# A change to a kernel

A Trainium2 kernel in Tile for eight cores. Each change is traced through the code before it is run; then its result is given, and at the end why.

## The inputs

From the reference program:

~~~python
kernel_name = 'mk_conv_preact_d2_conv_nhwc768_r2_c73782'
~~~

The reference program's inputs, by name, type and shape, before any split over the cores:

~~~text
x: bfloat16 [2, 48, 48, 384]
L0_conv_registers: bfloat16 [16, 384]
L0_conv_qkv_w: bfloat16 [1152, 384]
L0_conv_qkv_b: bfloat16 [1152]
L0_conv_out_w: bfloat16 [384, 384]
L0_conv_out_b: bfloat16 [384]
L1_conv_qkv_w: bfloat16 [1152, 384]
L1_conv_qkv_b: bfloat16 [1152]
L1_conv_proj_w: bfloat16 [384, 384]
L1_conv_proj_b: bfloat16 [384]
L1_conv_rel_pos_h: bfloat16 [63, 32]
L1_conv_rel_pos_w: bfloat16 [63, 32]
~~~

## The kernel

This version passes the check below. Parts that the changes do not touch are left out, as marked.

~~~python
import contextlib
import numpy as np
import ml_dtypes
from concourse import bass, mybir
BF = mybir.dt.bfloat16
F32 = mybir.dt.float32
I32 = mybir.dt.int32
ALU = mybir.AluOpType
AF = mybir.ActivationFunctionType
AX = mybir.AxisListType
C = 384
NH = 12
TOK = 576
NTOK = 2304
# ... lines 15 to 17 left out
KT = 118
# ... lines 19 to 31 left out
def _select_np():
    sel = np.zeros((128, 4, 9, 64), np.float32)
    for j in range(4):
        a_, b_, d = [32 * ((j + n) % 4) for n in (1, 2, 3)]
        def add(k, base, hi, col, val):
# ... lines 37 to 50 left out
def _blocks():
    out = []
    for rb in range(3):
        for cb in range(3):
            out.append((4 * rb, 16 * cb, 4 * rb, min(max(16 * cb - 3, 0), 26)))
    return out
def _mask_np():
    m = np.zeros((4, KT, NBLK, 2, 64), np.float32)
    for c in range(4):
        for bi, (qr, qc, kr, kc) in enumerate(_blocks()):
# ... lines 61 to 72 left out
def _group_np():
    ch = np.arange(C).reshape(3, 128).T
    g = (ch[:, :, None] // 12 == np.arange(32)).astype(np.float32)
    gt = np.zeros((128, C), np.float32)
    gt[:32] = np.arange(C)[None, :] // 12 == np.arange(32)[:, None]
    bm = (np.arange(128)[:, None] // 32 == np.arange(4)).astype(np.float32)
    return np.ascontiguousarray(np.concatenate([g.reshape(128, 96) / 12.0, gt, bm], 1))
def _blockones_np():
    p = np.arange(128) // 32
    same = p[:, None] == p[None, :]
    turned = (p[:, None] + 3) % 4 == p[None, :]
    return np.concatenate([np.eye(128), same, turned], 1).astype(ml_dtypes.bfloat16)
HEADROOM = 70.0
# ... lines 86 to 88 left out
ALLC = [list(range(8))]
def kernel(tc, ins, outs):
# ... lines 91 to 98 left out
    pid = nc.partition_id()
    with tc.sbuf_pool(name="flags", bufs=1) as fp:
        bad = fp.tile([1, 1], I32, name="bad")
        _forward(tc, ins, outs, consts, pid, bad, False)
        flag = nc.values_load(bad[:], min_val=0, max_val=128)
        with tc.If(flag > 0):
            _forward(tc, ins, outs, consts, pid, None, True)
def _forward(tc, ins, outs, consts, pid, bad, slow):
# ... lines 107 to 110 left out
    with contextlib.ExitStack() as st:
        E = mybir.EngineType
        per = st.enter_context(tc.sbuf_pool(name="per", bufs=1))
        l0 = contextlib.ExitStack()
        p0 = l0.enter_context(tc.sbuf_pool(name="p0", bufs=1))
        r0 = l0.enter_context(tc.sbuf_pool(name="r0", bufs=3))
        ps0 = l0.enter_context(tc.tile_pool(name="ps0", bufs=2, space=bass.MemoryType.PSUM))
        pools = {"p": ps0}
        def ps_s2():
            return ps0.tile([128, 1024], F32, name="T", tag="T")
        def ps_m():
            return pools["p"].tile([128, 512], F32, name="M", tag="M", bufs=4 if pools["p"] is ps0 else 2)
        idb = per.tile([128, 384], BF, name="idb")
        nc.sync.dma_start(out=idb[:], in_=consts["ident"][:, :])
# ... lines 125 to 133 stand in the diff
        xin = stage(1)[0:96]
        w0raw, w1raw = [stage(5), stage(4)], [stage(3), stage(2)]
        xh0 = p0.tile([72, 2, C], BF, name="xh0")
        xh1 = p0.tile([72, 2, C], BF, name="xh1")
        nc.sync.dma_start(
            out=xin, in_=xf[bass.ds(pid * TOK, TOK), :].rearrange("(t p) c -> p t c", p=96)
        )
        nc.sync.dma_start(
            out=xh0[:],
            in_=xf[bass.ds(((pid + 7) & 7) * TOK + 432, 144), :].rearrange("(t p) c -> p t c", p=72),
        )
        nc.sync.dma_start(
            out=xh1[:],
            in_=xf[bass.ds(((pid + 1) & 7) * TOK, 144), :].rearrange("(t p) c -> p t c", p=72),
        )
        def load_raw(eng, qkv, out, raw):
            src = ins[qkv][:, :].rearrange("(t p) c -> p t c", p=128)
            eng.dma_start(out=raw[0][:, 0:3, :], in_=src[:, 0:3, :])
            eng.dma_start(out=raw[0][:, 3:6, :], in_=src[:, 3:6, :])
            eng.dma_start(out=raw[1][:, 0:3, :], in_=src[:, 6:9, :])
            eng.dma_start(out=raw[1][:, 3:6, :], in_=ins[out][:, :].rearrange("(t p) c -> p t c", p=128))
        load_raw(nc.sync, "L0_conv_qkv_w", "L0_conv_out_w", w0raw)
        gall = per.tile([128, 484], F32, name="gall")
        nc.sync.dma_start(out=gall[:], in_=consts["group"][:, :])
        regs = p0.tile([16, C], BF, name="regs")
        nc.sync.dma_start(out=regs[:], in_=ins["L0_conv_registers"][:, :])
        braw = p0.tile([24, 128], BF, name="braw")
        for o, (k, n) in zip(
# ... lines 162 to 166 left out
        nc.sync.dma_start(
            out=mask[:], in_=consts["mask"][bass.ds((pid & 3) * KT, KT), :].rearrange("p (a b) -> p a b", a=NBLK)
        )
        rph = p0.tile([63, 2, 4, 32], BF, name="rph")
        for n, k in enumerate(("L1_conv_rel_pos_h", "L1_conv_rel_pos_w")):
            for j in range(4):
                nc.sync.dma_start(out=rph[:, n, j, :], in_=ins[k][:, :])
        ab = per.tile([128, 60, 128], BF, name="ab")
        ones = per.tile([1, 128], BF, name="ones")
# ... lines 176 to 183 left out
        sxc = ps_m()
# ... lines 185 to 189 left out
        for kt in range(3):
            cs = slice(kt * 128, kt * 128 + 128)
            for t in range(6):
                nc.tensor.transpose(sxb[kt][:, 144 + 96 * t : 240 + 96 * t], xin[:, t, cs], ident[:96, :96])
        for kt in range(3):
            cs = slice(kt * 128, kt * 128 + 128)
# ... lines 196 to 198 left out
        def pack_stats(bs, pool, tag, ncol):
# ... lines 200 to 204 left out
            nc.vector.tensor_tensor(p3[:, :, 1], mv[:, :, 0], mv[:, :, 0], ALU.mult)
            nc.vector.tensor_copy(p3[:, :, 0], mv[:, :, 0])
            nc.vector.tensor_tensor(p3[:, :, 1], p3[:, :, 1], mv[:, :, 1], ALU.add)
            return pay
        half = per.tile([128, 2], F32, name="half")
        nc.gpsimd.memset(half[:], 0.5)
        def root(v):
            nc.gpsimd.tensor_tensor(v, v, half[:, 0 : v.shape[1]], ALU.pow)
        eps_t = {}
# ... lines 214 to 220 stand in the diff
            )
            g = ps_m()
            for kt in range(3):
                nc.tensor.matmul(
                    g[0:32, 0:2], gall[:, 32 * kt : 32 * kt + 32], tot[:, 2 * kt : 2 * kt + 2],
                    start=kt == 0, stop=kt == 2,
                )
            g32 = pool.tile([32, 2], F32, name="g32" + tag)
            nc.vector.tensor_scalar(g32[:], g[0:32, 0:2], 0.25, None, ALU.mult)
            m, e2 = g32[:, 0:1], g32[:, 1:2]
            v = pool.tile([32, 2], F32, name="var" + tag)
            nc.vector.scalar_tensor_tensor(v[:, 0:1], m, m, e2, ALU.mult, ALU.subtract)
            nc.vector.tensor_scalar(v[:, 0:1], v[:, 0:1], 0.0, None, ALU.min)
            nc.scalar.activation(v[:, 0:1], v[:, 0:1], AF.Sqrt, scale=-1.0, bias=eps_t[eps][0:32, :])
            nc.vector.reciprocal(g32[:, 1:2], v[:, 0:1])
            if times_r:
# ... lines 237 to 250 stand in the diff
        for kt in range(3):
            for i in range(2):
                nc.vector.bn_stats(bs0[:, kt, i, :], sxb[kt][:, 144 + 288 * i : 432 + 288 * i])
        pay0 = pack_stats(bs0, p0, "0", 6)
        with tc.collective(replica_groups=ALLC, shared_outs=[st0[:]], sems=1) as cc:
            inc = cc.remote_dma_broadcast_einops(
                st0[:], pay0[:], remote_sem=cc.sems[0], repeat="R p f -> S p R f"
            )
            cc.wait_inc(cc.sems[0], inc, acquire=[st0[:]])
        for kt in range(3):
            nc.scalar.copy(xraw[:, kt, :], sxb[kt][:, 0:864])
        def load_wt(raw, dst, engs, kts=range(3)):
            for kt in kts:
# ... lines 264 to 269 left out
                engs[kt](dst[:, kt, :], sb[:, 0:1536])
        w0 = p0.tile([128, 3, 1536], BF, name="w0")
        load_wt(w0raw, w0, [nc.scalar.copy, nc.vector.tensor_copy, nc.scalar.copy])
        bias = per.tile([128, 24], F32, name="bias")
        bcol = per.tile([128, 24], BF, name="bcol")
        m = ps_m()
        mb = m[:].bitcast(BF)
        nc.tensor.transpose(mb[:, 0:24], braw[:], ident[:24, :24])
        nc.vector.tensor_copy(bias[:], mb[:, 0:24])
        nc.vector.tensor_copy(bcol[:], mb[:, 0:24])
        xn = p0.tile([128, 3, 880], BF, name="xn")
        m = ps_m()
        mb = m[:].bitcast(BF)
        for kt in range(3):
            nc.tensor.transpose(mb[:, 16 * kt : 16 * kt + 16], regs[:, kt * 128 : kt * 128 + 128], ident[:16, :16])
        nc.vector.tensor_copy(xn[:, :, 864:880], mb[:, 0:48].rearrange("p (a b) -> p a b", a=3))
        def bias_row(w, bv, bo, name):
            m = ps_m()
            for kt in range(3):
                nc.tensor.matmul(
                    m[0:1, 0:C], bcol[:, bv + kt : bv + kt + 1], w[:, kt, 1152:1536], start=kt == 0, stop=False
# ... lines 291 to 295 left out
            row = per.tile([1, C], BF, name=name)
            nc.vector.tensor_copy(row[:], m[0:1, 0:C])
            return row
        rs, nb = group_norm(st0, p0, "0", 1e-5, True)
        for kt in range(3):
            nc.vector.tensor_scalar(
                xn[:, kt, 0:864], xraw[:, kt, :], rs[:, kt : kt + 1], nb[:, kt : kt + 1], ALU.mult, ALU.add
            )
        kall = p0.tile([128, 3, 880], BF, name="kall")
        qall = p0.tile([128, 3, TOK], BF, name="qall")
        amx = p0.tile([128, 2, 3], F32, name="amx")
        def gather(dst, src, bi, eng):
            _, _, kr, kc = blocks[bi]
            for kt in range(3):
                s = src[:, kt, 0:864].rearrange("p (r c) -> p r c", c=48)[:, kr : kr + 10, kc : kc + 22]
                eng.tensor_copy(dst[:, kt, 0:220].rearrange("p (r c) -> p r c", c=22), s)
            eng.tensor_copy(dst[:, :, 220:236], src[:, :, 864:880])
        for hg in range(3):
            s = ps_s2()
            for c0, c1 in ((0, 512), (512, 880)):
                for kt in range(3):
                    nc.tensor.matmul(
                        s[:, c0:c1],
                        w0[:, kt, C + hg * 128 : C + hg * 128 + 128],
# ... lines 320 to 337 left out
            nc.scalar.activation(
# ... lines 339 to 341 left out
                bias=bias[:, hg : hg + 1],
# ... lines 343 to 361 left out
        xk = per.tile([128, 3, 18, 128], BF, name="xk")
        x1 = per.tile([128, 3, TOK + 2], BF, name="x1")
        xsend = p0.tile([128, 3, TOK], BF, name="xsend")
# ... lines 365 to 380 left out
        def q_of(j, hg, bi):
            qr, qc, _, _ = blocks[bi]
            q = qall[32 * j : 32 * j + 32, hg, :].rearrange("p (r c) -> p r c", c=48)
            return q[:, qr : qr + 4, qc : qc + 16]
        def l0_scores(bi, kblk):
            ps = []
# ... lines 387 to 407 left out
        def l0_scores_slow(bi, kblk):
# ... lines 409 to 418 left out
            ps = [r0.tile([KT, 2, 384], BF, name="p0t", tag="p0t", bufs=6) for _ in range(2)]
            for hg in range(3):
                for j in range(4):
                    qc = r0.tile([128, 64], BF, name="qcs", bufs=2)
                    P = slice(32 * j, 32 * j + 32)
# ... lines 424 to 439 left out
        def l0_v(vs, t, xblk):
# ... lines 441 to 449 left out
            eng = nc.vector.tensor_copy if t else nc.scalar.copy
# ... lines 451 to 477 left out
        def l0_out(bis, on):
# ... lines 479 to 486 left out
            for ot in range(3):
                for kt in range(3):
                    nc.tensor.matmul(
                        m[:, ot * 128 : ot * 128 + n],
                        w0[:, kt, 1152 + ot * 128 : 1280 + ot * 128],
# ... lines 492 to 495 left out
                nc.tensor.matmul(
                    m[:, ot * 128 : ot * 128 + n], ob0[:, ot * 128 : ot * 128 + 128], ones[:, 0:n], start=False, stop=True
                )
            for b2, bi in enumerate(bis):
                qr, qc, _, _ = blocks[bi]
# ... lines 501 to 503 left out
                nc.vector.tensor_tensor(
                    blk(x1[:, :, 0:TOK]), a.rearrange("p k (r c) -> p k r c", c=16), blk(xraw[:, :, 144:720]), ALU.add
                )
        w1 = per.tile([128, 3, 1536], BF, name="w1")
        ext = per.tile([128, 2, 96], BF, name="ext")
        rev = per.tile([128, 2, 64], BF, name="rev")
        exh = per.tile([128, 60], BF, name="exh")
        relb = per.tile([128, 2], F32, name="relb")
        def l1_consts_a():
            load_wt(w1raw, w1, [nc.scalar.copy] * 3)
            load_onehot(2)
            load_onehot(3)
        def l1_consts_t():
            m = ps_m()
# ... lines 518 to 524 left out
            for n in range(2):
                r = rev[:, n, 0:63]
                ap = bass.AP(r.tensor, r.offset + 62, [list(r.ap[0]), [-1, 63]])
                nc.vector.tensor_copy(ext[:, n, 32:95], ap)
                nc.vector.tensor_copy(ext[:, n, 0:32], rev[:, n, 62:63].to_broadcast([128, 32]))
            nc.vector.tensor_copy(exh[:, 0:59], ext[:, 0, bass.ds(36 - (pid & 3) * 12, 59)])
        def l1_consts_b():
            rq = p0.tile([128, 2, 64], BF, name="rq")
            nc.vector.tensor_tensor(rq[:, :, 0:63], rev[:, :, 0:63], rev[:, :, 0:63], ALU.mult)
            m = ps_m()
# ... lines 535 to 539 left out
            nc.vector.tensor_scalar(relb[:], relb[:], 4.0, 1e-30, ALU.mult, ALU.max)
            root(relb[:])
            nc.gpsimd.tensor_tensor(relb[:, 0:1], relb[:, 0:1], relb[:, 1:2], ALU.add)
        def l1_consts_ab(j):
            P = slice(32 * j, 32 * j + 32)
            a, b, d = [32 * ((j + n) % 4) for n in (1, 2, 3)]
            def win(s, n, off, w):
                return bass.AP(s.tensor, s.offset + off, [list(s.ap[0]), [1, n], [1, w]])
            def last(s, n, w):
                return bass.AP(s.tensor, s.offset + 47, [list(s.ap[0]), [1, n], [0, w]])
            eng = nc.gpsimd
            hs, ws = exh[P, :], ext[P, 1, :]
            eng.tensor_copy(ab[P, 0:12, 32 * j : 32 * j + 32], ident[P, P].unsqueeze(1).to_broadcast([32, 12, 32]))
            eng.tensor_tensor(ab[P, 0:12, a : a + 32], win(hs, 12, 0, 32), last(hs, 12, 32), ALU.subtract)
            eng.tensor_tensor(ab[P, 0:12, d + 2 : d + 17], win(hs, 12, 32, 15), last(hs, 12, 15), ALU.subtract)
            eng.tensor_tensor(ab[P, 12:60, b : b + 32], win(ws, 48, 0, 32), last(ws, 48, 32), ALU.subtract)
            eng.tensor_tensor(ab[P, 12:60, d + 17 : d + 32], win(ws, 48, 32, 15), last(ws, 48, 15), ALU.subtract)
        xblks = [r0.tile([128, 3, NK], BF, name="xblk", tag="xblk", bufs=NBLK) for _ in range(NBLK)]
        l1_consts_t()
        for bi in range(NBLK):
# ... lines 560 to 566 stand in the diff
                for kt in range(3):
                    nc.vector.tensor_copy(
                        xsend[:, i, 192 * kt : 192 * kt + 192].rearrange("p (b v j) -> p v b j", v=4, j=8),
                        x1[:, kt, t].rearrange("p (v b j) -> p v b j", v=4, j=8),
# ... lines 571 to 577 stand in the diff
            def stats_rows(i):
                for kt in range(3):
                    nc.vector.bn_stats(bs1[:, kt, i, :], x1[:, kt, 192 * i : 192 * i + 192])
            pss, outs_ = {}, []
            for bi in range(NBLK + 1):
                if bi < NBLK:
                    if bi + 1 < NBLK:
                        load_kblk(bi + 1)
# ... lines 586 to 592 left out
                if bi >= 1:
                    b = bi - 1
                    if b % 2 == 0:
                        o = ps_m()
# ... lines 597 to 605 left out
                    if b % 2 == 1 or b == NBLK - 1:
                        bis = (b - 1, b) if b % 2 else (b,)
                        outs_.append((bis, l0_norm(o, b // 2, 64 * len(bis))))
            l0_out(*outs_.pop())
            stats_rows(2)
            pay1 = pack_stats(bs1, per, "1", 7)
            nc.vector.tensor_reduce(pay1[:, 6:7], min0[:], AX.X, ALU.min)
            inc1 = cc.remote_dma_broadcast_einops(
                st1[:], pay1[:], remote_sem=cc.sems[3], repeat="R p f -> S p R f"
            )
# ... lines 616 to 624 stand in the diff
        r1 = st.enter_context(tc.sbuf_pool(name="r1", bufs=2))
        pools["p"] = st.enter_context(tc.tile_pool(name="pp", bufs=1, space=bass.MemoryType.PSUM))
        def ps_s():
# ... lines 628 to 639 stand in the diff
                tile_piece(R, i, nc.vector.tensor_copy)
        bq = p1.tile([128, 3], F32, name="bq")
        nc.vector.tensor_scalar(bq[:], bias[:, 12:15], SCALE, None, ALU.mult)
        wps = ps_m()
# ... lines 644 to 663 stand in the diff
        bqs = p1.tile([128, 3], F32, name="bqs")
        def halves(s):
            return s[:].rearrange("p (a b) -> p a b", a=2)[:, :, 0:288]
        def q_proj(hg):
            s = ps_s()
            for hh in (1, 0):
                w = 288 + 2 * hh
                for kt in range(3):
                    nc.tensor.matmul(
                        s[:, hh * 512 : hh * 512 + w],
                        w1[:, kt, hg * 128 : hg * 128 + 128],
                        x1[:, kt, hh * 288 : hh * 288 + w],
                        start=kt == 0,
                        stop=kt == 2,
                    )
            nc.vector.tensor_scalar(bqs[:, hg : hg + 1], s[:, 800:801], bq[:, hg : hg + 1], s[:, 801:802], ALU.add, ALU.add)
# ... lines 680 to 699 stand in the diff
                for kt in range(3):
                    nc.tensor.matmul(
                        ps[:, t0 * 128 : (t0 + w) * 128],
                        w1[:, kt, C + hg * 128 : C + hg * 128 + 128],
                        xk[:, kt, tt + t0 : tt + t0 + w, :],
                        start=kt == 0,
                        stop=kt == 2,
                    )
        def k_max(hg, i, sq, ps):
            w = sq.shape[1]
            for b0 in range(0, w, 512):
                b1 = min(w, b0 + 512)
                nc.tensor.matmul(ps[:, b0:b1], turned, sq[:, b0:b1], start=True, stop=True)
            nc.vector.tensor_reduce(km[:, hg, i : i + 1], ps[:, 0:w], AX.X, ALU.max)
        def k_shift(hg, n):
            v = p1.tile([128, 1], F32, name=f"v2{hg}")
            nc.vector.tensor_reduce(v[:], km[:, hg, 0:n], AX.X, ALU.max)
            if hg == 0:
                nc.scalar.activation(v[:], v[:], AF.Sqrt, bias=eps_t[1e-30][:])
                eng = nc.vector
            else:
                root(v[:])
                eng = nc.gpsimd
            eng.tensor_scalar(v[:], v[:], relb[:, 0:1], -1.02, ALU.add, ALU.mult)
# ... lines 724 to 737 stand in the diff
                for kt in range(3):
                    nc.tensor.matmul(
                        ps[:, i * 128 : i * 128 + 128],
                        xk[:, kt, tt, :],
                        w1[:, kt, 768 + hg * 128 : 896 + hg * 128],
                        start=kt == 0,
                        stop=kt == 2,
                    )
            pv = ps[:, 0 : n * 128].rearrange("p (t b e) -> p t b e", b=4, e=32)
            for pr in range(2):
                vd = v1[:, t0 : t0 + n, 2 * hg + pr, :].rearrange("p t (b e) -> p t b e", e=32)[:, :, 0:3:2, :]
                evac(vd, pv[:, :, 2 * pr : 2 * pr + 2, :])
        def rel_quarter(cq, spread=True):
            if spread:
                banks = [f()[:, 0:432] for f in (ps_m, ps_m, ps_o, ps_o)]
            else:
                banks = [t[:, o : o + 432] for t in (ps_s(), ps_s()) for o in (0, 512)]
            o4 = [b.rearrange("p (k r c) -> p k r c", k=3, r=12) for b in banks]
            Ps = [slice(32 * j, 32 * j + 32) for j in range(4)]
            q4 = [
                qT[P, :, :].rearrange("p k (r c) -> p k r c", c=48)[:, :, :, 12 * cq : 12 * cq + 12] for P in Ps
            ]
            for i in range(12):
                for j in range(4):
                    nc.tensor.matmul(
                        o4[j][:, :, i, :], ab[Ps[j], 11 - i, :], q4[j][:, :, i, :], start=i == 0, stop=False
                    )
            for cl in range(12):
                qw = 12 * cq + cl
                for j in range(4):
                    nc.tensor.matmul(
                        o4[j][:, :, :, cl], ab[Ps[j], 12 + 47 - qw, :], q4[j][:, :, :, cl],
                        start=False, stop=cl == 11,
                    )
            qa = qaug[:].rearrange("p (k j) (r c) -> p k j r c", j=4, c=48)
            for j in range(4):
                eng = nc.scalar.copy if j % 2 else nc.vector.tensor_copy
                eng(qa[:, :, j, :, 12 * cq : 12 * cq + 12], o4[j])
        qA = {}
        qB = p1.tile([128, 6, 9, 128], BF, name="qB")
        def sel_mm(out, pr, g, c0, c1):
            for s_ in range(2):
                h = 2 * pr + s_
# ... lines 781 to 804 stand in the diff
                for k in range(3):
                    sel_mm(ps[:, 128 * k : 128 * k + 128], pr, g0 + k, 448, 576)
# ... lines 807 to 847 stand in the diff
                for kt in range(3):
                    nc.tensor.matmul(
                        m[:, 2 * hg : 2 * hg + 2], w1[:, kt, 768 + 128 * hg : 896 + 128 * hg], x1[:, kt, TOK : TOK + 2],
                        start=kt == 0, stop=kt == 2,
                    )
            for hg in range(3):
                nc.vector.tensor_scalar(
                    bcol[:, 18 + hg : 19 + hg], m[:, 2 * hg : 2 * hg + 1], bias[:, 18 + hg : 19 + hg],
                    m[:, 2 * hg + 1 : 2 * hg + 2], ALU.add, ALU.add,
                )
        ob = {}
        def bias_o2():
            ob["1"] = bias_row(w1, 18, 21, "ob1")
        def background(hg):
            spans = [(i, 3 * i) for i in range(6)]
            jobs = []
# ... lines 864 to 887 stand in the diff
        def vw(tt, h):
            return v1[:, tt, h // 2, 32 * (h % 2) : 32 * (h % 2) + 64]
        minA = p1.tile([128, 6], F32, name="minA")
        minB = p1.tile([128, 6], F32, name="minB")
        dp = st.enter_context(tc.tile_pool(name="dp", bufs=2, space=bass.MemoryType.DRAM))
        rcB = p1.tile([128, 128], F32, name="rcB")
# ... lines 894 to 901 stand in the diff
            return qA[pr][P, g, c0:c1] if q0 == 0 else qB[P, pr, g, c0:c1]
        def ks(pr, s_, tt):
            return kaug[pr][64 * s_ : 64 * s_ + 64, tt * 128 : tt * 128 + 128]
        def heads_fast(q0, n, done):
            LAG = 2
            per_bank = 512 // n
            tiles = []
            for ip in range(6):
                for t0 in range(0, 18, per_bank):
                    tiles.append((ip, list(range(t0, min(18, t0 + per_bank)))))
            os_, ps = {}, {}
            def pv(it):
                ip, tts = tiles[it]
                if ip not in os_:
                    os_[ip] = ps_o()
                o, p = os_[ip], ps.pop(it)
                for i, tt in enumerate(tts):
# ... lines 919 to 926 left out
                if tts[-1] == 17:
                    done(ip, o)
            waiting = []
            for it, (ip, tts) in enumerate(tiles):
                s = ps_s()
                for i, tt in enumerate(tts):
# ... lines 933 to 940 left out
                w = len(tts) * n
                p = r1.tile([128, 1024], BF, name="p1t", tag="p1t", bufs=6)
                nc.scalar.activation(
                    p[:].rearrange("p (a b) -> p a b", a=2)[:, :, 0:w],
                    s[:].rearrange("p (a b) -> p a b", a=2)[:, :, 0:w],
                    AF.Exp,
                )
                ps[it] = p
                waiting.append(it)
# ... lines 950 to 956 stand in the diff
                    pv(waiting.pop(0))
            for it in waiting:
                pv(it)
            while todo:
                todo.pop(0)[1]()
        def heads_slow(q0, n, done):
            for ip in range(6):
                while todo and q0 == 0 and todo[0][0] <= 18 * ip:
                    todo.pop(0)[1]()
                o = ps_o()
                for s_ in range(2):
                    for t0 in range(0, n, 128):
                        slow_head(q0, t0, min(128, n - t0), ip, s_, o)
                done(ip, o)
                catch_up(True)
        def slow_head(q0, t0, w, ip, s_, o):
            def scores(c0, c1):
                s = ps_s()
                for tt in range(c0 // 128, c1 // 128):
                    nc.tensor.matmul(
                        s[:w, tt * 128 - c0 : tt * 128 - c0 + 128], qs(ip, s_, tt, q0, t0, t0 + w), ks(ip, s_, tt),
# ... lines 978 to 980 left out
            mx = r1.tile([128, 3], F32, name="mxl")
            for i, (c0, c1) in enumerate(CH):
                s = scores(c0, c1)
                nc.vector.tensor_reduce(mx[:w, i : i + 1], s[:w, 0 : c1 - c0], AX.X, ALU.max)
            nm = r1.tile([128, 1], F32, name="nml")
            nc.vector.tensor_reduce(nm[:w, :], mx[:w, :], AX.X, ALU.max, negate=True)
            for i, (c0, c1) in enumerate(CH):
                s = scores(c0, c1)
                e = r1.tile([128, 1024], BF, name="p1t", tag="p1t", bufs=6)
                nc.scalar.activation(e[:w, 0 : c1 - c0], s[:w, 0 : c1 - c0], AF.Exp, bias=nm[:w, :])
                for u in range(0, (c1 - c0) // 128, 2):
                    m = ps_m()
# ... lines 993 to 997 left out
                    pt = r1.tile([128, 2, 128], BF, name="ptl", bufs=1)
                    nc.vector.tensor_copy(pt[:, :, 0:w], mb[:, 0:256].rearrange("p (a b) -> p a b", a=2)[:, :, 0:w])
                    for v in range(2):
                        tt = c0 // 128 + u + v
                        nc.tensor.matmul(
                            o[64 * s_ : 64 * s_ + 64, t0 : t0 + w], vw(tt, 2 * ip + s_), pt[:, v, 0:w],
# ... lines 1004 to 1006 left out
        def later(delay, fn):
            late.append((tick[0] + delay, fn))
# ... lines 1009 to 1011 left out
        def attend(q0, n):
            oT = r1.tile([128, 3, n], BF, name=f"oT{n}", bufs=1)
            def put(ip, src, rc):
                for s_, ob in ((0, 0), (1, 96)):
                    h = 2 * ip + s_
                    eng = nc.gpsimd if big else nc.vector
                    eng.tensor_tensor(
                        oT[32 * (h % 4) : 32 * (h % 4) + 32, h // 4, 0:n],
                        src[ob : ob + 32, 0:n], rc[ob : ob + 32, 0:n], ALU.mult,
# ... lines 1021 to 1029 left out
            def done_big(ip, o):
                osb = r1.tile([128, 448], F32, name="osb")
                nc.vector.tensor_scalar(
                    osb[:], o[:, 0:448], 0.0, 3e38, ALU.add, ALU.min, accum_out=minA[:, ip : ip + 1]
# ... lines 1034 to 1036 left out
                sm = r1.tile([112, 8], F32, name="sm")
                rc = r1.tile([128, 448], F32, name="rc")
# ... lines 1039 to 1041 left out
                later(7, lambda: recip(sm, d2, rc))
                later(15, lambda: put(ip, osb, rc))
            def recip(sm, d2, rc):
# ... lines 1045 to 1047 left out
                for s_, ob in ((0, 0), (1, 96)):
                    nc.sync.dma_start(out=rc[ob : ob + 32, :], in_=d2[s_ : s_ + 1, :].to_broadcast([32, 448]))
# ... lines 1050 to 1053 left out
        def finish(q0, n, yall, oT):
            y = r1.tile([128, 4, C], BF, name="y1", bufs=1)
            tts = [(t, min(128, n - t * 128)) for t in range((n + 127) // 128)]
            for t, w in tts:
                m = ps_m()
                for kt in range(3):
                    nc.tensor.matmul(
                        m[:w, 0:C], oT[:, kt, t * 128 : t * 128 + w], w1[:, kt, 1152:1536], start=kt == 0, stop=False
# ... lines 1062 to 1067 left out
                        start=False,
                        stop=False,
                    )
                nc.tensor.matmul(m[:w, 0:C], ones[:, 0:w], ob["1"][:], start=False, stop=True)
                nc.vector.tensor_copy(y[:w, t, :], m[:w, 0:C])
            last = bad is not None and q0 + n == TOK
            if last:
                nc.vector.memset(flg[:], 1.0)
# ... lines 1076 to 1092 stand in the diff
                        flall[:], flg[:], remote_sem=cc.sems[0], repeat="R p f -> S p (R f)"
                    )
# ... lines 1095 to 1101 stand in the diff
                nc.vector.memset(fb[:, 1:2], 1.0)
                nc.vector.tensor_scalar(fb[:, 0:1], flg[:], LOST, None, ALU.is_lt)
                m = ps_m()
# ... lines 1105 to 1111 stand in the diff
~~~

## The check

Each version is built for the chip and then run in the instruction-level simulator with its race detector on. The run must end, and the outputs must be finite and agree with the reference within bounds. A version can fail by a data race, a semaphore race, a deadlock, NaN or inf, wrong values, a read of memory that it has not written, or a refusal by the build. The simulator fills memory that was never written with NaN and refuses most reads of bytes that still belong to an earlier tile. Tile gives a tile its slot at its first write; tiles of one tag take their slots in the order in which the code first writes them, while other ready work may be reordered; a deadlock over slots is found when the kernel is built.

## Change 1, to the kernel above

~~~diff
--- before.py
+++ after.py
@@ -125,9 +125,8 @@
         ident = idb[:, 0:128]
         bones = idb[:, 128:256]
         turned = idb[:, 256:384]
-        every = per.tile([128, 8, 3, TOK], BF, name="every")
-        every_r = every[:]
-        scr = every[:].rearrange("p a b c -> p (a b c)")
+        every = [per.tile([128, 8, TOK], BF, name=f"every{i}") for i in range(3)]
+        scr = [e[:].rearrange("p a c -> p (a c)") for e in every]
         kaug = [per.tile([128, NTOK], BF, name=f"kaug{h}") for h in range(6)]
         def stage(h):
             return kaug[h][:].rearrange("p (t c) -> p t c", t=6)
@@ -214,7 +213,7 @@
         for e in (1e-5, 1e-30):
             eps_t[e] = per.tile([128, 1], F32, name=f"eps{len(eps_t)}")
             nc.vector.memset(eps_t[e][:], e)
-        def group_norm(allst, pool, tag, eps, times_r):
+        def group_norm(allst, pool, tag, eps, times_r, busy=None):
             tot = pool.tile([128, 6], F32, name="tot" + tag)
             nc.vector.tensor_reduce(
                 tot[:], allst[:, bass.ds(pid & 4, 4), 0:6].rearrange("p r f -> p f r"), AX.X, ALU.add
@@ -237,14 +236,23 @@
                 nc.vector.scalar_tensor_tensor(g32[:, 0:1], m, -1.0, g32[:, 1:2], ALU.mult, ALU.mult)
             else:
                 nc.vector.tensor_scalar(g32[:, 0:1], m, -1.0, None, ALU.mult)
+            hl = pool.tile([32, 2, 2], BF, name="hl" + tag)
+            nc.vector.tensor_copy(hl[:, 0, :], g32[:])
+            nc.vector.tensor_tensor(hl[:, 1, :], g32[:], hl[:, 0, :], ALU.subtract)
+            if busy:
+                busy(4)
             for ot in range(3):
                 nc.tensor.matmul(
-                    g[:, 8 + 2 * ot : 10 + 2 * ot], gall[0:32, 96 + 128 * ot : 224 + 128 * ot], g32[:],
-                    start=True, stop=True,
+                    g[:, 8 + 4 * ot : 12 + 4 * ot], gtb[:, 128 * ot : 128 * ot + 128],
+                    hl[:].rearrange("p a b -> p (a b)"), start=True, stop=True,
                 )
             gs = pool.tile([128, 3, 2], F32, name="gs" + tag)
-            nc.vector.tensor_copy(gs[:], g[:, 8:14].rearrange("p (a b) -> p a b", a=3))
+            g4 = g[:, 8:20].rearrange("p (a b c) -> p a b c", a=3, b=2)
+            nc.vector.tensor_copy(gs[:], g4[:, :, 0, :])
+            nc.vector.tensor_tensor(gs[:], gs[:], g4[:, :, 1, :], ALU.add)
             return gs[:, :, 1], gs[:, :, 0]
+        gtb = per.tile([32, C], BF, name="gtb")
+        nc.gpsimd.tensor_copy(gtb[:], gall[0:32, 96:480])
         st0 = per.tile([128, 8, 6], F32, name="st0")
         st1 = per.tile([128, 8, 7], F32, name="st1")
         bs0 = p0.tile([128, 3, 2, 6], F32, name="bs0")
@@ -560,7 +568,7 @@
             gather(xblks[bi], xn, bi, nc.gpsimd)
         for j in range(4):
             l1_consts_ab(j)
-        with tc.collective(replica_groups=ALLC, shared_outs=[st1[:], every[:]], sems=4) as cc:
+        with tc.collective(replica_groups=ALLC, shared_outs=[st1[:]] + [e[:] for e in every], sems=4) as cc:
             incs = []
             def send_rows(i):
                 t = slice(192 * i, 192 * i + 192)
@@ -571,7 +579,7 @@
                     )
                 incs.append(
                     cc.remote_dma_broadcast_einops(
-                        every_r[:, :, i, :], xsend[:, i, :], remote_sem=cc.sems[i], repeat="R p f -> S p R f"
+                        every[i][:], xsend[:, i, :], remote_sem=cc.sems[i], repeat="R p f -> S p R f"
                     )
                 )
             bs1 = per.tile([128, 3, 3, 6], F32, name="bs1")
@@ -616,9 +624,9 @@
             send_rows(2)
             l1_consts_a()
             for i in range(2):
-                cc.wait_inc(cc.sems[i], incs[i], acquire=[every_r[:, :, i, :]])
+                cc.wait_inc(cc.sems[i], incs[i], acquire=[every[i][:]])
             cc.wait_inc(cc.sems[3], inc1, acquire=[st1[:]])
-            cc.wait_inc(cc.sems[2], incs[2], acquire=[every_r[:, :, 2, :]])
+            cc.wait_inc(cc.sems[2], incs[2], acquire=[every[2][:]])
         l0.close()
         st.enter_context(tc.manual_schedule(engines={E.PE, E.Activation, E.DVE, E.Pool}))
         p1 = st.enter_context(tc.sbuf_pool(name="p1", bufs=1))
@@ -628,12 +636,15 @@
             return pools["p"].tile([128, 1024], F32, name="S", tag="S", bufs=2)
         def ps_o():
             return pools["p"].tile([128, 512], F32, name="O", tag="O", bufs=2)
-        ev = scr.rearrange("p (u k t) -> p u k t", k=3, t=192)
+        v1 = p1.tile([128, 18, 6, 96], BF, name="v1")
+        nc.gpsimd.memset(v1[:, :, :, 32:64], 1.0)
+        hr = p1.tile([128, 1], F32, name="hr")
+        nc.gpsimd.memset(hr[:], HEADROOM)
         def tile_piece(R, i, copy):
             u = 3 * R + i
             copy(
                 xk[:, :, 6 * (u // 4) : 6 * (u // 4) + 6, 32 * (u % 4) : 32 * (u % 4) + 32],
-                ev[:, bass.ds((pid & 4) * 3 + u, 1), :, :].rearrange("p a k (b w) -> p (a k) b w", w=32),
+                every[i][:, bass.ds((pid & 4) + R, 1), :].rearrange("p a (k b w) -> p (a k) b w", k=3, w=32),
             )
         for i in range(2):
             for R in range(4):
@@ -644,20 +655,18 @@
         def keep_busy(n):
             for _ in range(n):
                 nc.tensor.matmul(wps[:], ident, ab[:, 0:4, :], start=True, stop=True)
-        keep_busy(14)
-        rs, nm = group_norm(st1, p1, "1", 1e-5, False)
-        keep_busy(4)
+        keep_busy(16)
+        rs, nm = group_norm(st1, p1, "1", 1e-5, False, keep_busy)
+        keep_busy(3)
         qcol, kcol, vcol = slice(0, C), slice(C, 2 * C), slice(2 * C, 3 * C)
         for kt in range(3):
             nc.vector.tensor_scalar(w1[:, kt, qcol], w1[:, kt, qcol], rs[:, kt : kt + 1], SCALE, ALU.mult, ALU.mult)
             nc.scalar.activation(w1[:, kt, kcol], w1[:, kt, kcol], AF.Identity, scale=rs[:, kt : kt + 1])
         nc.gpsimd.tensor_copy(x1[:, :, TOK], nm)
         nc.gpsimd.tensor_tensor(x1[:, :, TOK + 1], nm, x1[:, :, TOK], ALU.subtract)
-        for kt in range(3):
-            nc.gpsimd.tensor_scalar(w1[:, kt, vcol], w1[:, kt, vcol], rs[:, kt : kt + 1], None, ALU.mult)
         for R in range(4):
-            tile_piece(R, 2, nc.gpsimd.tensor_copy if R % 2 else nc.scalar.copy)
-        kst = scr[:, 0:6912].rearrange("p (k t) -> p k t", k=3)
+            tile_piece(R, 2, nc.vector.tensor_copy)
+        kst = [e[:, 0:NTOK] for e in scr]
         qT = p1.tile([128, 3, TOK], BF, name="qT")
         qn = p1.tile([128, 3, TOK], BF, name="qn")
         qsq = p1.tile([128, 3, TOK], BF, name="qsq")
@@ -680,20 +689,30 @@
             nc.scalar.activation(
                 qT[:, hg, :].rearrange("p (a b) -> p a b", a=2), halves(s), AF.Identity, bias=bqs[:, hg : hg + 1]
             )
-        v1 = p1.tile([128, 18, 6, 96], BF, name="v1")
-        nc.gpsimd.memset(v1[:, :, :, 32:64], 1.0)
         qaug = p1.tile([128, NH, TOK], BF, name="qaug")
         km = p1.tile([128, 3, 6], F32, name="km")
         def q_norm(hg):
-            s = ps_s()
-            for hh in range(2):
-                nc.tensor.matmul(
-                    s[:, hh * 512 : hh * 512 + 288], turned, qsq[:, hg, hh * 288 : hh * 288 + 288],
-                    start=True, stop=True,
-                )
-            nc.scalar.activation(
-                qn[:, hg, :].rearrange("p (a b) -> p a b", a=2), halves(s), AF.Sqrt, bias=eps_t[1e-30][:]
-            )
+            sq, out = qsq[:, hg, :], qn[:, hg, :]
+            if hg == 0:
+                nc.vector.tensor_tensor(sq, qT[:, hg, :], qT[:, hg, :], ALU.mult)
+            else:
+                nc.gpsimd.tensor_tensor(sq, qT[:, hg, :], qT[:, hg, :], ALU.mult)
+            hs = [slice(0, 288), slice(288, 576)]
+            if hg == 0:
+                s = ps_s()
+                ps = [s[:, 0:288], s[:, 512:800]]
+            else:
+                ps = [ps_m()[:, 0:288] for _ in hs]
+            for p, h in zip(ps, hs):
+                nc.tensor.matmul(p, turned, sq[:, h], start=True, stop=True)
+            if hg == 0:
+                nc.scalar.activation(
+                    out.rearrange("p (a b) -> p a b", a=2), halves(s), AF.Sqrt, bias=eps_t[1e-30][:]
+                )
+            else:
+                for p, h in zip(ps, hs):
+                    nc.vector.tensor_scalar(out[:, h], p, 1e-30, None, ALU.max)
+                nc.gpsimd.tensor_tensor(out, out, half[:, 0:1].to_broadcast([128, TOK]), ALU.pow)
         def k_mm(hg, tt, n, ps):
             for t0 in range(0, n, 4):
                 w = min(4, n - t0)
@@ -724,14 +743,11 @@
             for j in range(4):
                 d = 32 * ((j + 3) % 4)
                 out, x = qaug[d : d + 1, 4 * hg + j, :], qn[d : d + 1, hg, :]
-                if hg == 0 and j % 2:
-                    nc.scalar.activation(out, x, AF.Identity, scale=v[d : d + 1, :], bias=hr[d : d + 1, :])
-                else:
-                    eng.tensor_scalar(out, x, v[d : d + 1, :], HEADROOM, ALU.mult, ALU.add)
+                eng.tensor_scalar(out, x, v[d : d + 1, :], HEADROOM, ALU.mult, ALU.add)
         def k_dma(hg):
             for j in range(4):
                 d = 64 * (j % 2)
-                nc.sync.dma_start(out=kaug[2 * hg + j // 2][d : d + 32, :], in_=kst[32 * j : 32 * j + 32, hg, :])
+                nc.sync.dma_start(out=kaug[2 * hg + j // 2][d : d + 32, :], in_=kst[hg][32 * j : 32 * j + 32, :])
         def v_group(hg, t0, n, ps, evac):
             for i in range(n):
                 tt = t0 + i
@@ -781,24 +797,22 @@
                 nc.tensor.matmul(
                     out[64 * s_ : 64 * s_ + 64, :], sel[:, h % 4, g, :], qaug[:, h, c0:c1], start=True, stop=True
                 )
-        def q_first(pr):
-            qA[pr] = r1.tile([128, 9, 448], BF, name="qA", tag="qA", bufs=2)
-            for i, g in enumerate(range(0, 9, 2)):
-                n = min(2, 9 - g)
-                ps = ps_s()
-                for k in range(n):
-                    sel_mm(ps[:, 512 * k : 512 * k + 448], pr, g + k, 0, 448)
-                (nc.scalar.copy if i % 2 else nc.vector.tensor_copy)(
-                    qA[pr][:, g : g + n, :], ps[:].rearrange("p (a b) -> p a b", a=2)[:, 0:n, 0:448]
-                )
+        def q_first():
+            qA[0] = r1.tile([128, 9, 448], BF, name="qA", tag="qA", bufs=2)
+            for g in range(4):
+                ps = ps_m() if g % 2 else ps_o()
+                sel_mm(ps[:, 0:448], 0, g, 0, 448)
+                (nc.vector.tensor_copy if g % 2 else nc.scalar.copy)(qA[0][:, g, :], ps[:, 0:448])
+        def v_job(hg, t0):
+            v_group(hg, t0, min(4, 18 - t0), ps_m(), nc.vector.tensor_copy)
         def q_jobs(pr):
             def job(g):
-                if g == 0:
+                if g == 0 and pr:
                     qA[pr] = r1.tile([128, 9, 448], BF, name="qA", tag="qA", bufs=2)
                 ps = ps_m()
                 sel_mm(ps[:, 0:448], pr, g, 0, 448)
                 nc.vector.tensor_copy(qA[pr][:, g, :], ps[:, 0:448])
-            return [(18 * (pr - 1), lambda g=g: job(g)) for g in range(9)]
+            return [(max(0, 18 * (pr - 1)), lambda g=g: job(g)) for g in range(9)]
         def q_late(pr):
             def job(g0):
                 ps = ps_m()
@@ -807,41 +821,39 @@
                 nc.vector.tensor_copy(qB[:, pr, g0 : g0 + 3, :], ps[:, 0:384].rearrange("p (a b) -> p a b", a=3))
             return [(0, lambda g0=g0: job(g0)) for g0 in (0, 3, 6)]
         CH = ((0, 1024), (1024, 2048), (2048, 2304))
-        hr = p1.tile([128, 1], F32, name="hr")
-        nc.gpsimd.memset(hr[:], HEADROOM)
         for hg in range(3):
             q_proj(hg)
-        nc.vector.tensor_tensor(qsq[:], qT[:], qT[:], ALU.mult)
         sqs = []
-        for a in range(3):
+        def k_first(a):
             ps = ps_s()
             k_mm(0, 6 * a, 6, ps)
-            ksl = kst[:, 0, 768 * a : 768 * a + 768]
+            ksl = kst[0][:, 768 * a : 768 * a + 768]
             sq = r1.tile([128, 1024], BF, name="p1t", tag="p1t", bufs=6)
             if a == 1:
                 nc.vector.tensor_copy(ksl, ps[:, 0:768])
+                nc.gpsimd.tensor_tensor(sq[:, 0:768], ksl, ksl, ALU.mult)
             else:
                 nc.scalar.copy(ksl, ps[:, 0:768])
-            nc.scalar.activation(sq[:, 0:768], ps[:, 0:768], AF.Square)
+                nc.scalar.activation(sq[:, 0:768], ps[:, 0:768], AF.Square)
             sqs.append(sq)
-            if a == 0:
-                rel_quarter(1)
-            if a == 1:
-                rel_quarter(3)
+        k_first(0)
+        rel_quarter(1)
+        k_first(1)
+        q_norm(0)
+        rel_quarter(3)
+        k_first(2)
         k_dma(0)
-        q_norm(0)
-        rel_quarter(0, True)
-        for a in range(3):
-            k_max(0, a, sqs[a][:, 0:768], ps_s())
-        rel_quarter(2, True)
+        k_max(0, 0, sqs[0][:, 0:768], ps_s())
+        rel_quarter(0)
+        k_max(0, 2, sqs[2][:, 0:768], ps_s())
+        k_max(0, 1, sqs[1][:, 0:768], ps_s())
+        rel_quarter(2)
         k_shift(0, 3)
-        q_norm(1)
-        q_norm(2)
+        for kt in range(3):
+            nc.gpsimd.tensor_scalar(w1[:, kt, vcol], w1[:, kt, vcol], rs[:, kt : kt + 1], None, ALU.mult)
         dummy = p1.tile([128, 1], F32, name="dummy")
         nc.scalar.activation(dummy[:], hr[:], AF.Exp, scale=-1.0)
-        q_first(0)
-        for i, (t0, n) in enumerate(((0, 8), (8, 8), (16, 2))):
-            v_group(0, t0, n, ps_s(), nc.scalar.copy if i == 1 else nc.vector.tensor_copy)
+        q_first()
         def bias_o():
             m = ps_m()
             for hg in range(3):
@@ -864,24 +876,26 @@
             def k_job(i):
                 ps = ps_m()
                 k_mm(hg, 3 * i, 3, ps)
-                ksl = kst[:, hg, 384 * i : 384 * i + 384]
+                ksl = kst[hg][:, 384 * i : 384 * i + 384]
                 nc.vector.tensor_copy(ksl, ps[:, 0:384])
             def n_job(i):
                 if i == 0:
                     k_dma(hg)
                 sq = r1.tile([128, 1024], BF, name="p1t", tag="p1t", bufs=6)
-                ksl = kst[:, hg, 768 * i : 768 * i + 768]
+                ksl = kst[hg][:, 768 * i : 768 * i + 768]
                 nc.gpsimd.tensor_tensor(sq[:, 0:768], ksl, ksl, ALU.mult)
                 for u in range(2):
                     k_max(hg, 2 * i + u, sq[:, 384 * u : 384 * u + 384], ps_m())
             jobs = [lambda i=i: k_job(i) for i in range(6)]
+            jobs.append(lambda: q_norm(hg))
             jobs += [lambda i=i: n_job(i) for i in range(3)]
             jobs.append(lambda: k_shift(hg, 6))
-            jobs += [
-                lambda t0=t0: v_group(hg, t0, min(4, 18 - t0), ps_m(), nc.vector.tensor_copy) for t0 in range(0, 18, 4)
-            ]
+            jobs += [lambda t0=t0: v_job(hg, t0) for t0 in range(0, 18, 4)]
             return [(0, f) for f in jobs]
-        todo = q_jobs(1) + background(1) + q_jobs(2) + q_jobs(3) + background(2) + q_jobs(4) + q_jobs(5)
+        v_first = [(0, lambda t0=t0: v_job(0, t0)) for t0 in range(0, 18, 4)]
+        q4 = q_jobs(0)[4:]
+        todo = v_first[0:2] + q4[0:2] + [v_first[2], q4[2], v_first[3], q4[3], v_first[4], q4[4]]
+        todo += q_jobs(1) + background(1) + q_jobs(2) + q_jobs(3) + background(2) + q_jobs(4) + q_jobs(5)
         todo += [(0, bias_o), (0, bias_o2)]
         for pr in range(6):
             todo += q_late(pr)
@@ -894,8 +908,9 @@
         nc.vector.memset(rcB[:], 1.0)
         flg = p1.tile([128, 1], F32, name="flg")
         flall = p1.tile([128, 8], F32, name="flall")
-        yA = scr[:, 0 : 8 * 4 * C].rearrange("p (r t c) -> p r t c", r=8, t=4)
-        yB = xk[:].rearrange("p k r t -> p (k r t)")[:, 0 : 8 * C].rearrange("p (r t c) -> p r t c", r=8, t=1)
+        xkf = xk[:].rearrange("p k r t -> p (k r t)")
+        yv = [e[:, 0 : 8 * C] for e in scr] + [xkf[:, 0 : 8 * C], xkf[:, 8 * C : 16 * C]]
+        yv = [v.rearrange("p (r c) -> p r c", r=8) for v in yv]
         def qs(pr, s_, tt, q0, c0, c1):
             g = (tt // 6) * 3 + (tt % 6) // 2
             P = slice(64 * s_, 64 * s_ + 64)
@@ -950,7 +965,7 @@
                 tick[0] += 1
                 catch_up()
                 if len(waiting) >= LAG + 2:
-                    for _ in range(2):
+                    for _ in range(3 if it < 54 else 2):
                         if todo and q0 == 0 and it >= todo[0][0]:
                             todo.pop(0)[1]()
                     pv(waiting.pop(0))
@@ -1076,17 +1091,14 @@
                 for t, P in ((minA, slice(32, 64)), (minA, slice(64, 96)), (minB, slice(0, 32)), (minB, slice(96, 128))):
                     nc.vector.tensor_reduce(flg[P, :], t[P, :], AX.X, ALU.min)
                 nc.vector.tensor_tensor(flg[:], flg[:], pay1[:, 6:7], ALU.min)
-            parts = [(yall[:, :, 0 : n // 128, :], y[:, 0 : n // 128, :])]
-            if n % 128:
-                parts.append((yall[: n % 128, :, n // 128, :], y[: n % 128, n // 128, :]))
+            parts = [(yall[t][:w], y[:w, t, :]) for t, w in tts]
             with tc.collective(
                 replica_groups=ALLC, shared_outs=[d for d, _ in parts] + [flall[:]] * last, sems=1
             ) as cc:
                 inc = 0
                 for d, src in parts:
                     inc += cc.remote_dma_broadcast_einops(
-                        d, src, remote_sem=cc.sems[0],
-                        repeat="R p k f -> S p R k f" if len(src.shape) == 3 else "R p f -> S p R f",
+                        d, src, remote_sem=cc.sems[0], repeat="R p f -> S p R f"
                     )
                 if last:
                     inc += cc.remote_dma_broadcast_einops(
@@ -1095,7 +1107,7 @@
                 cc.wait_inc(cc.sems[0], inc, acquire=[d for d, _ in parts] + [flall[:]] * last)
             for t, w in tts:
                 dst = of.rearrange("(r t) c -> t r c", r=8)[q0 + t * 128 : q0 + t * 128 + w]
-                nc.sync.dma_start(out=dst, in_=yall[:w, :, t, :])
+                nc.sync.dma_start(out=dst, in_=yall[t][:w])
             if last:
                 nc.vector.tensor_reduce(flg[:], flall[:], AX.X, ALU.min)
                 fb = p1.tile([128, 2], BF, name="fb")
@@ -1105,7 +1117,7 @@
                 nc.tensor.matmul(m[0:1, 0:1], fb[:, 0:1], fb[:, 1:2], start=True, stop=True)
                 nc.vector.tensor_copy(bad[:], m[0:1, 0:1])
         oA = attend(0, 448)
-        later(16, lambda: finish(0, 448, yA, oA))
+        later(16, lambda: finish(0, 448, yv[0:4], oA))
         oB = attend(448, 128)
         catch_up(True)
-        finish(448, 128, yB, oB)
+        finish(448, 128, yv[4:5], oB)
~~~

### Trace

**Step 1, the hunks in order.**
- `every` becomes three tiles `[128, 8, TOK]` BF, and `scr` becomes three flat views.
- `group_norm` gains `busy`, a bf16 pair `hl`, and stationary `gtb` (new, in `per`). Its output moves to `g[:, 8:20]`.
- The collective's `shared_outs`, the sends and the acquires name `every[i]`.
- `v1` and `hr` move earlier. `tile_piece` reads `every[i]`.
- `keep_busy` counts change. The `vcol` scaling moves later, and the last pieces go to VectorE.
- `kst` becomes a list. `q_norm` is split by `hg`, and `k_shift` loses its ACT branch.
- `q_first` does g 0..3 through ps_m/ps_o. `v_job`, `q_jobs(0)` and `v_first` are new, and `k_first` is reordered.
- `todo` is reordered, with three pops per trip while `it < 54`.
- `yA`/`yB` become five views `yv`. `finish` sends one broadcast per t.

**Step 2, the split of `every`.** The old size is 8·3·576·2 = 27648 bytes per partition; the new is 3·9216 = 27648. The destination `every[i][:]` is [128, 8, 576] against `xsend[:, i, :]` of [128, 576], which fits `R p f -> S p R f`. In `tile_piece`, `(k b w)` with k=3, w=32 gives b=6, so the source is [128, 3, 6, 32], equal to the `xk` slice. For R=0, i=0, u=0, the target is tiles 0..5, columns 0..31. For R=1, i=1, u=4, the target is tiles 6..11, columns 0..31. For R=3, i=2, u=11, the target is tiles 12..17, columns 96..127. The old index `(pid & 4)*3 + u` is slot (pid&4)+R, piece i, so the same bytes are meant. Each piece's acquire covers its whole tile.

**Step 3, `group_norm`.** Who writes `gtb` before it is read? `nc.gpsimd.tensor_copy(gtb[:], gall[0:32, 96:480])` stands before the first call, and 0/1 is exact in bf16. `g32` has both columns written before `hl`. The matmul is K=32, [32,128] by [32,4], both operands bf16, giving four columns. With ot=2 the output is 16:20, inside 8:20. `g4` splits it into (3, 2, 2), so high plus low gives back about 16 bits. The add takes one PSUM input, which the PSUM rule allows. Each of the three `start=True` matmuls clears the bank's bits, but none accumulates, and `g[0:32, 0:2]` keeps its data (the Trainium skill, PSUM: bits are cleared, data is not).

**Step 4, `busy(4)`.** It writes `wps`, while `g` is another `M` tile. Tag M has two slots, wps and g, and nothing else of M is written until `keep_busy(3)` has ended. No slot waits on a later instruction.

**Step 5, early `v1` and `hr`.** Both are in `p1`, opened above the memsets, and `hr` is still read by `dummy` after its memset. The memset columns 32:64 do not meet the `vd` blocks 0:32 and 64:96.

**Step 6, moved `vcol` scaling.** Who reads `w1[:, kt, 768:1152]` early? `q_proj` reads 0:384 and `k_mm` reads 384:768. `v_group` and `bias_o` run only from `todo`, after the scaling. The value is scaled once per column, as before.

**Step 7, `q_norm`.** For hg=0 the square is on VectorE, the matmuls fill 0:288 and 512:800, and `halves` reads exactly those. For hg 1 and 2, two M tiles are written, and VectorE clamps them into `qn` (one PSUM input). GpSimd then raises `qn` to 0.5, with SBUF operands only. GpSimd never touches PSUM. 1e-30 is in bf16 range, so no root of a negative occurs. The extra bf16 rounding changes only a shift of the scores that is constant along a softmax row.

**Step 8, start order.** Before `k_max(0, 1)`, `sqs[1]` is written by GpSimd from `ksl`; the three maxima fill `km[:, 0, 0:3]`, and `k_shift(0, 3)` reads those three. It comes after all four `rel_quarter` calls, so the shift row is not overwritten. Tag S tiles are each evacuated by instructions written before the next reuse needs them.

**Step 9, are q columns ready?** With n=448 there is one tt per tile, so 108 tiles. g = (tt//6)·3 + (tt%6)//2, so g 0..3 serve tiles 0..7, and g 4..8 are first used at tiles 8, 10, 12, 14, 16. Jobs start at it=3, when `waiting` holds four. The trip at it=3 pops v0, v1, q g4; it=5 pops g5, v2, g6; it=7 pops v3, g7, v4; it=9 pops g8. Each lands before its tile. `pv(0)` at it=3 follows v0 (tt 0..3), and `pv(4)` at it=7 is long after v1. `if g == 0 and pr` makes no second qA[0], and `max(0, …)` keeps those thresholds at 0.

**Step 10, later jobs.** Jobs 10..18 are q_jobs(1), done by it=15, before tile 18. Jobs 19..34 are background(1), ending at it=25. q_jobs(2) starts at it=25, when scores of tile 17, the last reader of qA[0], are already written. q_jobs(3) runs at 37..41, after qA[1]'s last tile 35. background(2) runs at 43..53, before head group 2 at tile 72. q_jobs(4) starts at 55 with two pops, after qA[2]'s last tile 53.

n_jobs of background(1) are jobs 26, 27, 28, at it 19, 21, 21. At it=21 the live tiles are p18..p21, and sq0's `k_max` is already written. sq1 makes five live, and sq2 six at most. Slots come from a free pool, so sq2 needs no wait on `pv(18)`, which comes later. In background(2), it=47 holds p44..p47 plus two sq, which is six. That closes on six buffers.

**Step 12, the slow branch.** At ip=0 the pops run while the threshold is 0, so v_first, q4, q_jobs(1) and background(1) precede `slow_head`. At ip=5 the bound is 90, above q_jobs(5)'s 72, so all drains.

**Step 13, `kst` and `yv`.** `kst[hg]` uses 0:2304 of 4608, and the pieces it overwrites were copied to `xk` earlier. `yv[0..2]` take 3072 of 4608. `yv[3]` and `yv[4]` take 0:3072 and 3072:6144 of xk's 6912, disjoint. Are `xk` and `kst` still read when finish A sends? `while todo` empties the jobs inside `heads_fast(0, …)`, and `later(16, …)` comes after. The destinations stand in `shared_outs`.

**Step 14, `finish`.** For n=448, tts is 128, 128, 128, 64, with four views; `yall[3][:64]` is [64, 8, 384] from `y[:64, 3, :]`. `inc` sums all sends, and one wait meets the total. For n=128 one view is used. The output DMA's [w, 8, C] matches.

**Step 15, space.** Growth is `gtb` at 768 bytes plus tiny `hl` tiles; the total cannot be formed.

**Step 16, weighing.** No fault stands. The riskiest new access is finish A's remote write into `xk` through `yv[3]`. It is closed by `while todo: todo.pop(0)[1]()` together with the listing in `shared_outs`. Next is the qA[0] filling race against tile 8, closed by the order of `todo`. Uses of `scr` in left-out lines cannot be checked. A pass is expected.

Verdict before the run: it passes the check (chance of passing: 86 in 100).

### Result

The version passed the check.

## Why change 1 passed

A near version produced NaN or inf:

~~~text
concourse.bass_interp.WorkerFailure: Worker process crashed during simulation: 1 (exit code 1)
Worker 1 raised bass_rust.NonfiniteError: dt.float32@S_1995_set:[[1024, 128], [512, 2], [1, 448]]_acted has 8 nonfinite elements, 0.006975446428571428%
~~~

From that version to this one:

~~~diff
--- before.py
+++ after.py
@@ -848,6 +848,6 @@
         k_max(0, 2, sqs[2][:, 0:768], ps_s())
         k_max(0, 1, sqs[1][:, 0:768], ps_s())
+        rel_quarter(2)
         k_shift(0, 3)
-        rel_quarter(2)
         for kt in range(3):
             nc.gpsimd.tensor_scalar(w1[:, kt, vcol], w1[:, kt, vcol], rs[:, kt : kt + 1], None, ALU.mult)
~~~

The case rests on a write-after-write order visible in the code. `rel_quarter(cq)` evacuates its four banks with `eng(qa[:, :, j, :, 12 * cq : 12 * cq + 12], o4[j])`. That writes all 128 partitions and all three `k`, so it covers the row `d = 32 * ((j + 3) % 4)` of each head.

`k_shift(0, 3)` writes that same row, `qaug[d : d + 1, 4 * hg + j, :]`, with the negative bound times the norm plus `HEADROOM`. `heads_fast` then applies `AF.Exp` with no bias and no row maximum, so this row alone keeps the exponent small.

In the passing version `rel_quarter(2)` is the last quarter written and `k_shift(0, 3)` follows, so the shift survives for every query. Groups 1 and 2 get theirs later, from `background`.

The near version swaps the two lines. Quarter 2's copy then replaces the shift of heads 0 to 3 for columns 24 to 35 of 48, that is 144 of 576 queries. The replacement value depends on columns of `ab` whose writer is left out; likely zero. Unshifted scores overflow in places. The message fits: an activation result over a `[1, 448]` pair from tag `S` with 8 nonfinite of 114688 elements. It does not name `qaug`.

No rule of the chip is involved, and no run of the near version on a chip is shown.

The trace in hindsight. Step 8 holds the deciding point: "It comes after all four `rel_quarter` calls, so the shift row is not overwritten." It names both the order and the overwrite that the near version shows. Step 16 ranks the remote write into `xk` as riskiest and does not return to the shift row. The recounts agree: 108 tiles, `g` 4 first used at tile 8, six buffers of `p1t` at it=21 and it=47, and `xk` at 6912 elements. The pass settles the doubt about space in step 15 and, for the simulator only, the one about left-out uses of `scr` in step 16. Step 15 rested on a total that could not be formed.

To carry over. When calls that fill one buffer are reordered, check whether a full-partition copy also covers a row that another call fills separately, and that the separate fill is written last.
